# A change to a kernel

A Trainium2 kernel in raw Bass. Each change is traced through the code before it is run; then its result is given, and at the end why.

## The inputs

From the reference program:

~~~python
kernel_name = 'mk_audio_tower_d1_tok_audfeat4096_r4_b67b80'
~~~

The reference program's inputs, by name, type and shape:

~~~text
x: float32 [32, 256, 256]
L0_tok_W_proj: float32 [1024, 1024]
L0_tok_b_proj: float32 [1024]
L0_tok_ln_g: float32 [1024]
L0_tok_ln_b: float32 [1024]
L0_tok_W_wgen: float32 [1024, 40]
L0_tok_b_wgen: float32 [40]
L0_tok_W_ff: float32 [1024, 1024]
L0_tok_b_ff: float32 [1024]
L0_attn_w_qkv: float32 [1536, 1024]
L0_attn_b_qkv: float32 [1536]
L0_attn_w_o: float32 [1024, 512]
L0_attn_b_o: float32 [1024]
L0_ffn_up: float32 [16, 64, 256]
L0_ffn_down: float32 [16, 256, 64]
L0_ffn_perm: int32 [1024]
~~~

## The kernel

This version passes the check below. Parts that the changes do not touch are left out, as marked.

~~~python
import concourse.bass as bass
from concourse import mybir
from contextlib import ExitStack
BATCH, FRAMES, CHANNELS, STRIDE = 32, 256, 256, 4
SEQ = FRAMES // STRIDE
D = CHANNELS * STRIDE
TOKENS = BATCH * SEQ
P = 128
KB = D // P
N = 512
CH = TOKENS // N
TILES = N // P
TAPS, CONV_HEADS = 5, 8
# ... lines 14 to 17 left out
FF_HEADS, FF_IN, FF_MID = 16, 64, 256
FFB = 2 * FF_MID // P
# ... lines 20 to 25 left out
UNITS = TILES * CONV_HEADS
def audio_tower(nc, x_t, w_proj, w_ff, w_gen, w_qkv_t, w_o_t, up, down, vecs, perm, *outs):
# ... lines 28 to 34 left out
    band_s = nc.dram_tensor("band_s", [CH, UNITS * BAND], F32, kind="Internal").ap()
    ctx = ExitStack()
    with ctx:
# ... lines 38 to 40 left out
        def sem(name):
            return ctx.enter_context(nc.semaphore(name))
# ... lines 43 to 126 left out
        up_l = place("up_l", [P, KB, FF_MID], F32R, R1 + 8 * KIB)
        at = R1 + 32 * KIB
        dn_h = place("dn_h", [P, KB * 2 * len(SPLIT), P], F32R, at) if SPLIT else None
        dn_l = place("dn_l", [P, KB * 2 * len(SPLIT), P], F32R, at + 8 * KIB * len(SPLIT)) if SPLIT else None
        dn_f = place("dn_f", [P, KB * 2 * len(PLAIN), P], F32, at + 16 * KIB * len(SPLIT)) if PLAIN else None
        gt = place("gt", [P, FFB, N], F32, R2)
        hg = place("hg", [P, 2 * KB, N], F32, R2 + 16 * KIB)
        dd = place("dd", [P, KB, N], F32, R2 + 48 * KIB)
        xd_h = place("xd_h", [P, KB, N], F32R, E)
        xd_l = place("xd_l", [P, KB, N], F32R, E + 16 * KIB)
        mtd = [place(f"mtd{i}", [P, N], F32, at) for i, at in enumerate((E + 48 * KIB, R2 + 8 * KIB))]
        rtd = [place(f"rtd{i}", [P, N], F32, at) for i, at in enumerate((E + 50 * KIB, R2 + 10 * KIB))]
        bank = [ctx.enter_context(nc.psum_tensor(f"bank{i}", [P, N], F32)) for i in range(8)]
        LN_BANK = 6
        const_ld = sem("const_ld")
        masks_ok = sem("masks_ok")
        stage_ld = [sem(f"stage_ld{i}") for i in range(4)]
        w_hi = sem("w_hi")
        w_lo_v = sem("w_lo_v")
        w_lo_g = sem("w_lo_g")
        wg_ok = sem("wg_ok")
        wg_mm, wg_cent, wg_hi, wg_lo = sem("wg_mm"), sem("wg_cent"), sem("wg_hi"), sem("wg_lo")
        zero_ok, band_zeroed = sem("zero_ok"), [sem(f"band_zeroed{c}") for c in range(CH)]
        a_ld = [sem(f"a_ld{k}") for k in range(KB)]
        a_hi, a_lo, a_used, a_mm, a_ev = (sem(s) for s in ("a_hi", "a_lo", "a_used", "a_mm", "a_ev"))
        a_st = [sem(f"a_st{g}") for g in range(2)]
        ln_pool, ln_mean, ln_d, ln_sq, ln_var, ln_std, ln_rstd = (
            sem(s) for s in ("ln_pool", "ln_mean", "ln_d", "ln_sq", "ln_var", "ln_std", "ln_rstd"))
        st_copied, mean_st, rstd_st = sem("st_copied"), sem("mean_st"), sem("rstd_st")
        b_ld, y_cent = [sem(f"b_ld{n}") for n in range(CH)], sem("y_cent")
        xh_sc, y_scaled, y_b, yr_hi, yr_lo, yr_used, lg_ev, lgt_mm = (
            sem(s) for s in ("xh_sc", "y_scaled", "y_b", "yr_hi", "yr_lo", "yr_used", "lg_ev", "lgt_mm"))
        sm5, exp5, skewed = (sem(s) for s in ("sm5", "exp5", "skewed"))
        band_ld = [sem(f"band_ld{i}") for i in range(2)]
        yt_mm, at_mm, yt_ev, ar_ev = (
            sem(s) for s in ("yt_mm", "at_mm", "yt_ev", "ar_ev"))
        cv_mm, cv_hi, cv_lo, ff_mm, ff_ev, ff_add = (
            sem(s) for s in ("cv_mm", "cv_hi", "cv_lo", "ff_mm", "ff_ev", "ff_add"))
        res_ld = [sem(f"res_ld{i}") for i in range(2)]
        fo_st = [sem(f"fo_st{i}") for i in range(4)]
        c_ld, xc_sc, xc_hi, xc_lo, xc_used = (sem(s) for s in ("c_ld", "xc_sc", "xc_hi", "xc_lo", "xc_used"))
        v_mm, v_ev, qk_mm, q_ev, k_ev = (
            sem(s) for s in ("v_mm", "v_ev", "qk_mm", "q_ev", "k_ev"))
        s_mm, s_masked, s_max, s_sub, s_exp, s_sum, s_rec, s_norm = (
            sem(s) for s in ("s_mm", "s_masked", "s_max", "s_sub", "s_exp", "s_sum", "s_rec", "s_norm"))
        pt_mm, pt0_ev, pt1_ev, pv_mm, vo_ev, vo_st = (
            sem(s) for s in ("pt_mm", "pt0_ev", "pt1_ev", "pv_mm", "vo_ev", "vo_st"))
        vs_ld, vs_hi, vs_lo, vs_used, o_mm, o_ev = (
            sem(s) for s in ("vs_ld", "vs_hi", "vs_lo", "vs_used", "o_mm", "o_ev"))
        o_ld = [[sem(f"o_ld{i}{g}") for g in range(2)] for i in range(2)]
        o_st = [[sem(f"o_st{i}{g}") for g in range(2)] for i in range(2)]
        d_ld, d_cent = [sem(f"d_ld{i}") for i in range(2)], sem("d_cent")
        xd_sc, xd_hi, xd_lo = (sem(s) for s in ("xd_sc", "xd_hi", "xd_lo"))
        g_ld = [[sem(f"g_ld{i}{k}") for k in range(KB)] for i in range(2)]
        d_st = [sem(f"d_st{k}") for k in range(KB)]
        up_mm, gelu_ok, g_hi, g_lo, g_used, d_ev, dn_zero = (
            sem(s) for s in ("up_mm", "gelu_ok", "g_hi", "g_lo", "g_used", "d_ev", "dn_zero"))
        def since(e, s, c, per, k):
            if isinstance(c, int):
                if c * per + k > 0:
                    e.wait_ge(s, c * per + k)
            else:
                e.wait_ge(s, c * per + k)
        def chunks(e, first, last, body):
            body(first)
            if last - first > 1:
                with e.Fori(first + 1, last) as c:
# ... lines 194 to 199 left out
        def weight_units():
# ... lines 201 to 219 left out
            for head in range(0, FF_HEADS, 4):
                src = down[head:head + 4].rearrange("h (b p) d -> p h b d", p=P)
                units.append((src, None, None, "g"))
            for k in range(0, KB, 2):
                src = up[2 * k:2 * k + 4].rearrange("(a s) d m -> (s d) a m", s=2)
                units.append((src, up_h[:, k:k + 2, :], up_l[:, k:k + 2, :], "g"))
            return units
        units = weight_units()
        U_PROJ, U_FF, U_V, U_QK, U_O, U_DN, U_UP, U_END = 0, 16, 32, 40, 56, 64, 68, 72
# ... lines 229 to 234 left out
        def unit_load(e, u):
            if u >= 4:
                who = 0 if units[u - 4][3] == "v" else 1
                e.wait_ge((w_lo_v, w_lo_g)[who], lo_before[who][u - 3])
            src = units[u][0]
            if U_DN <= u < U_UP:
                for i in range(4):
                    e.dma_start(stage[:, u % 4, i * P:(i + 1) * P].rearrange("p (b d) -> p b d", b=2),
                                src[:, i]).then_inc(stage_ld[u % 4], 16)
            else:
                dst = stage[:, u % 4, :]
                if u >= U_UP:
                    for i in range(2):
                        for s in range(2):
                            e.dma_start(stage[64 * s:64 * s + 64, u % 4, i * FF_MID:(i + 1) * FF_MID],
                                        up[4 * (u - U_UP) + 2 * i + s]).then_inc(stage_ld[u % 4], 16)
                else:
                    e.dma_start(dst, src).then_inc(stage_ld[u % 4], 16)
# ... lines 253 to 263 left out
        def dn_part(t, kinds, u, s):
            per = 4 * len(kinds)
            part = t[:, per * (u - U_DN):per * (u - U_DN + 1), :]
            return part.rearrange("p (a s b) (c d) -> p a s b c d", a=2, b=2, c=2)[:, :, kinds.index(s), :, s, :]
# ... lines 268 to 288 left out
        def ln_sum_pool(g, L, blk):
            g.tensor_tensor(acc[:, :], blk(0), blk(1), ALU.add).then_inc(ln_pool, 1)
            for k in range(2, KB):
                since(g, ln_pool, L, 14, k - 1)
                g.tensor_tensor(acc[:, :], acc[:, :], blk(k), ALU.add).then_inc(ln_pool, 1)
# ... lines 294 to 297 left out
        def ln_center_dve(v, L, k, src, dst):
            if k == 0:
                since(v, ln_mean, L, 1, 1)
            v.tensor_tensor(dst, src, bank[LN_BANK][:, :], ALU.subtract).then_inc(ln_d, 1)
# ... lines 302 to 330 left out
        def stat_sum_pool(g, L, k, blk):
            if k > 1:
                since(g, ln_pool, L, 14, k - 1)
            g.tensor_tensor(acc[:, :], blk(0) if k == 1 else acc[:, :], blk(k), ALU.add).then_inc(ln_pool, 1)
# ... lines 335 to 339 left out
        def stat_center(e, L, S, k, src):
# ... lines 341 to 344 left out
            e.tensor_tensor(sq[:, k % 2, :], src, mean_t[:, :], ALU.subtract).then_inc(ln_d, 1)
# ... lines 346 to 373 left out
        def _(sp):
            for k in range(KB):
                unit_load(sp, U_PROJ + k)
# ... lines 377 to 380 left out
            for k in range(KB):
                unit_load(sp, U_PROJ + KB + k)
# ... lines 383 to 389 left out
            for u in range(U_FF, U_FF + 4):
                unit_load(sp, u)
# ... lines 392 to 410 left out
            def b_load(n):
                for g in range(2):
                    sp.wait_ge(a_st[g], 16 * (n + 1))
                if n in (1, 3):
                    sp.wait_ge(a_mm, CH * KB)
                elif n == 2:
                    sp.wait_ge(yt_mm, KB * n)
                sp.dma_start(db[n][:, :, :], h0_s[n]).then_inc(b_ld[n], 16)
                if n < CH - 1:
                    sp.wait_ge(mean_st, 16 * (n + 1))
                    sp.wait_ge(rstd_st, 16 * (n + 1))
                    if n > 0:
                        sp.wait_ge(y_scaled, KB * n)
                    sp.dma_start(mt[:, :], stat_s[n, 0].partition_broadcast(P)).then_inc(b_ld[n], 16)
                    sp.dma_start(rt[:, :], stat_s[n, 1].partition_broadcast(P)).then_inc(b_ld[n], 16)
            def band_skew(n):
                sp.wait_ge(sm5, n * 8 + 8)
                sp.wait_ge(band_zeroed[n], 32)
                dst = band_s[n].rearrange("(u n) -> u n", u=UNITS)[:, 0:P * (P + 1)]
                dst = dst.rearrange("u (t n) -> t u n", t=P)[:, :, 0:TAPS]
                sp.dma_start(dst, wk5[:, :, :]).then_inc(skewed, 16)
            def band_load(n):
                sp.wait_ge(skewed, 16 * (n + 1))
                if n == 0:
                    for c in range(CH):
                        sp.wait_ge(band_zeroed[c], 32)
                elif n == 1:
                    sp.wait_ge(a_mm, CH * KB)
                else:
                    sp.wait_ge(at_mm, n * KB)
                src = band_s[n].rearrange("(u n) -> u n", u=UNITS)[:, TAPS - 1:TAPS - 1 + P * P]
                src = src.rearrange("u (p n) -> p u n", p=P)
                dst = band0 if n == 0 else band
                for i in range(2):
                    part = slice(i * UNITS // 2, (i + 1) * UNITS // 2)
                    sp.dma_start(dst[:, part, :], src[:, part, :]).then_inc(band_ld[i], 16)
            for c in range(CH):
                if c + 1 < CH:
                    a_load(c + 1)
                    band_zero(c + 1)
                if c == CH - 1:
                    b_load(0)
                if c > 0:
                    stat_store(c - 1, 0)
                    stat_store(c - 1, 1)
                    band_skew(c - 1)
                if c == CH - 1:
# ... lines 458 to 468 stand in the diff
                unit_load(sp, u)
            def res_load(c, m):
                if 8 * c + m >= 2:
                    sp.wait_ge(ff_add, 8 * c + m - 1)
                sp.dma_start(res[:, m % 2, :], h0_s[c, :, m * N:(m + 1) * N]).then_inc(res_ld[m % 2], 16)
            def ff_store(c, m):
                sp.wait_ge(ff_add, 8 * c + m + 1)
                sp.dma_start(h1_s[c, :, m * N:(m + 1) * N], fo[m % 4][:, :]).then_inc(fo_st[m % 4], 16)
            def c_load(n):
                if n == 0:
                    sp.wait_ge(yt_mm, KB * (CH - 1))
                else:
                    sp.wait_ge(xc_lo, n * KB)
                for i in range(4):
                    sp.wait_ge(fo_st[i], 16 * 2 * (n + 1))
                sp.dma_start(dc[:, :, :], h1_s[n]).then_inc(c_ld, 16)
            for c in range(CH):
                if c == 1:
                    b_load(2)
                    band_load(2)
                if c == 2:
                    band_skew(3)
                    band_load(3)
                res_load(c, 0)
                res_load(c, 1)
                if c == CH - 1:
                    for u in range(U_V, U_V + 4):
                        unit_load(sp, u)
                for m in range(KB):
                    ff_store(c, m)
# ... lines 499 to 502 left out
            for u in range(U_V + 4, U_QK + 8):
                unit_load(sp, u)
            c_load(1)
            for u in range(U_QK + 8, U_O):
                unit_load(sp, u)
# ... lines 508 to 531 left out
            for c in range(CH):
                if c + 1 == CH:
                    for u in range(U_O, U_O + 4):
                        unit_load(sp, u)
                    vs_load(0)
                for m in range(PAIRS):
# ... lines 538 to 540 left out
                    if c + 1 == CH and m == 0:
                        for u in range(U_O + 4, U_DN):
                            unit_load(sp, u)
                    if c + 1 == CH and m == 1:
                            h2_load(0)
                            for u in range(U_DN, U_UP):
                                unit_load(sp, u)
            vs_load(1)
            h2_load(1)
            for u in range(U_UP, U_END):
                unit_load(sp, u)
# ... lines 552 to 583 left out
        def _(g):
# ... lines 585 to 589 left out
            for s in range(P // SEQ):
                part = slice(s * SEQ, (s + 1) * SEQ)
                g.wait_ge(masks_ok, 8 + 3 * s)
                g.affine_select(out=valid[part, :], in_=valid[part, :], compare_op=ALU.is_ge, fill=0.0,
                                base=1 - TAPS, pattern=[[1, TAPS]], channel_multiplier=1).then_inc(masks_ok, 1)
                g.wait_ge(masks_ok, 9 + 3 * s)
                g.affine_select(out=maskf[part, part], in_=maskf[part, part], compare_op=ALU.is_gt, fill=0.0,
                                base=0, pattern=[[1, SEQ]], channel_multiplier=-1).then_inc(masks_ok, 1)
                g.wait_ge(masks_ok, 10 + 3 * s)
                g.memset(negs[part, part], MASKED).then_inc(masks_ok, 1)
            g.wait_ge(masks_ok, 14)
            g.tensor_copy(masked[:, :], maskf[:, :]).then_inc(masks_ok, 1)
            for part in range(2):
                g.wait_ge(masks_ok, 15 + part)
                g.affine_select(out=fold[:, :], in_=fold[:, :], compare_op=ALU.not_equal, fill=1.0,
                                base=-part * LOGITS, pattern=[[-1, LOGITS]], channel_multiplier=1).then_inc(masks_ok, 1)
# ... lines 606 to 615 left out
            for u in range(U_FF, U_V):
# ... lines 617 to 652 left out
            for part in [x[:, :, :].bitcast(F32) for x in (dn_h, dn_l) if SPLIT] + [dn_f[:, :, :] for _ in PLAIN[:1]]:
                g.memset(part, 0.0).then_inc(dn_zero, 1)
# ... lines 655 to 702 left out
        def _(act):
# ... lines 704 to 722 left out
            def y_high(n, k, src):
                since(act, yr_used, n, 8, k - 1)
                act.activation(yr_h[:, k % 2, :], src[:, k, :], ACT.Copy).then_inc(yr_hi, 1)
            def gate_logits(n):
                since(act, yr_used, n, 8, 8)
                since(act, lgt_mm, n - 1, 1, 1)
                act.activation(lg[:, :], bank[7][0:2 * LOGITS, :], ACT.Copy).then_inc(lg_ev, 1)
            def gate_exp(n):
                since(act, sm5, n, 8, 4)
                act.activation(lg5[:, :, :], lg5[:, :, :], ACT.Exp).then_inc(exp5, 1)
            def turn_evac(n, h):
                since(act, yt_mm, n, 8, h + 1)
                since(act, cv_mm, n, 8, h - 1)
                act.activation(yt[:, h % 2, :], bank[YT_BANK + h % 2][:, :], ACT.Copy).then_inc(yt_ev, 1)
            def conv_high(n, h):
                since(act, cv_mm, n, 8, h + 1)
                act.activation(cv_h[:, h, :], bank[CV_BANK + h % 2][:, :], ACT.Copy).then_inc(cv_hi, 1)
            def ff_relu(c, m):
                since(act, ff_mm, c, 8, m + 1)
                since(act, fo_st[m % 4], c, 32, 16 * (m // 4))
                act.activation(fo[m % 4][:, :], bank[m][:, :], ACT.Relu,
                               bias=vec[:, B_FF + m:B_FF + m + 1]).then_inc(ff_ev, 1)
            def y_base(n, k):
                since(act, y_scaled, n, 8, k + 1)
                act.activation(db[n][:, k, :], db[n][:, k, :], ACT.Identity,
                               bias=vec[:, LN_B + k:LN_B + k + 1]).then_inc(y_b, 1)
            def y_late(k):
                act.wait_ge(yr_lo, 8 * (CH - 1) + k + 1)
                act.activation(db_late[:, k, :], db_late[:, k, :], ACT.Identity, scale=vec[:, LN_G + k:LN_G + k + 1],
                               bias=vec[:, LN_B + k:LN_B + k + 1]).then_inc(y_b, 1)
            def a_stats(n):
                y_high(n, 0, ho)
                y_high(n, 1, ho)
                y_high(n, 2, ho)
                stat_copy_act(act, n, n)
                for k in range(KB):
# ... lines 759 to 765 stand in the diff
                a_evac(c, A_GROUPS[0])
                if c == 0:
# ... lines 768 to 773 stand in the diff
                for k in range(KB - 1 if c + 1 < CH else 0):
                    a_high(c + 1, k)
                if c == CH - 1:
                    for k in range(KB):
                        y_base(0, k)
                a_evac(c, A_GROUPS[2])
                if c + 1 < CH:
                    a_high(c + 1, KB - 1)
            act.wait_ge(const_ld, 32)
            for c in range(CH):
                a_step(c)
            act.wait_ge(a_lo, KB * CH)
            for u in range(U_FF, U_FF + 4):
                unit_hi(act, u)
            for h in range(CONV_HEADS + 1):
                if h < CONV_HEADS:
                    turn_evac(0, h)
                if h > 0:
                    conv_high(0, h - 1)
            for i in range(2):
                act.wait_ge(a_st[i], 16 * CH)
            for u in range(U_FF + 4, U_FF + 8):
                unit_hi(act, u)
            def c_squares(n):
                for k in range(KB):
                    ln_square_act(act, n + CH, k, dc[:, k, :])
            def c_std(n):
                if isinstance(n, int) and n == 0:
                    last = lambda e: None
                else:
                    last = lambda e: since(e, xc_sc, n - 1, 8, 8)
                ln_std_act(act, n + CH, last)
            def xc_high(n, k):
                since(act, xc_sc, n, 8, k + 1)
                released(act, n - 1, k, KB, xc_used, qk_mm)
                act.activation(xc_h[:, k, :], dc[:, k, :], ACT.Copy).then_inc(xc_hi, 1)
            def b_step(c, ahead):
                first = c == 0
                if first:
                    for k in range(KB):
                        y_base(1, k)
                        unit_hi(act, U_FF + 8 + k)
                    act.wait_ge(mean_st, 16 * (CH - 1))
                    act.wait_ge(ln_pool, 14 * (CH - 1))
                if c == 1:
                    ln_std_act(act, CH - 1, lambda e: None)
                    for k in range(KB):
                        act.wait_ge(xh_sc, k + 1)
                        y_high(CH - 1, k, db_late)
                if c == 2:
                    for k in range(KB):
                        y_late(k)
                if not ahead:
                    c_squares(0)
                ff_relu(c, 0)
                ff_relu(c, 1)
                ff_relu(c, 2)
                if first:
# ... lines 832 to 840 stand in the diff
                    for k in range(KB):
                        xc_high(0, k)
                for m in range(3, 6):
                    ff_relu(c, m)
                for h in range(CONV_HEADS + 1):
                    if ahead and h < CONV_HEADS:
                        turn_evac(c + 1, h)
                    if h == CONV_HEADS:
                        ff_relu(c, 6)
                    if ahead and h > 0:
                        conv_high(c + 1, h - 1)
                ff_relu(c, 7)
            for c in range(CH - 1):
                b_step(c, True)
            b_step(CH - 1, False)
            def c_softmax_exp(c, m):
                for j in range(2):
                    since(act, s_sub, c, 8, 2 * m + j + 1)
                    act.activation(pr[:, j, :], pr[:, j, :], ACT.Exp).then_inc(s_exp, 1)
            def c_qk(c, m):
                since(act, qk_mm, c, 8, 2 * m + 1)
                since(act, s_mm, c, 8, 2 * m)
                act.activation(qk[:, 0, :], bank[0][:, :], ACT.Identity,
                               bias=vec[:, B_Q + m:B_Q + m + 1]).then_inc(q_ev, 1)
            def c_pt(c, m, banks=PT_BANK):
                since(act, pt_mm, c, 8, 2 * m + 1)
                since(act, pv_mm, c, 8, 2 * m - 1)
                act.activation(pt[:, 0, :], bank[banks[0]][:, :], ACT.Copy).then_inc(pt0_ev, 1)
            def c_vals(c, m):
                for j in range(2):
                    rowsj = slice(HEAD * j, HEAD * j + HEAD)
# ... lines 872 to 883 left out
            def vs_high(c, ks):
                for k in ks:
                    since(act, vs_ld, c, 16, 16)
                    released(act, c - 1, k, PAIRS, vs_used, o_mm)
                    src = vs0 if c == 0 else vs
                    act.activation(vs_h[:, k, :], src[:, k, :], ACT.Copy).then_inc(vs_hi, 1)
# ... lines 890 to 964 left out
            def gelus(c, a):
                for i in range(FFB):
# ... lines 967 to 993 left out
        def _(v):
# ... lines 995 to 998 left out
            for k in range(KB):
                unit_lo(v, U_PROJ + k)
                a_low(0, k)
            for k in range(KB):
                unit_lo(v, U_PROJ + KB + k)
            v.wait_ge(wg_ok, 16)
            v.wait_ge(const_ld, 32)
            for k in range(KB):
                v.tensor_scalar(out=wgs[:, k, :], in0=wg_raw[:, k, :], scalar1=vec[:, LN_G + k:LN_G + k + 1],
                                scalar2=None, op0=ALU.mult).then_inc(wg_ok, 1)
            v.wait_ge(wg_mm, 1)
            v.tensor_tensor(ccol[0:LOGITS, :], bank[7][0:LOGITS, 64:65], vec[0:LOGITS, B_GEN:B_GEN + 1],
                            ALU.add).then_inc(wg_cent, 1)
            v.wait_ge(wg_ok, 16 + KB)
            v.tensor_tensor(wgs[:, :, :], wgs[:, :, :], bank[7][:, 0:LOGITS].unsqueeze(1).to_broadcast([P, KB, LOGITS]),
                            ALU.subtract).then_inc(wg_cent, 1)
            v.wait_ge(wg_cent, 1)
            v.wait_ge(masks_ok, 17)
            v.tensor_scalar(out=diagc[0:LOGITS, :], in0=ident[0:LOGITS, 0:LOGITS], scalar1=ccol[0:LOGITS, 0:1],
                            scalar2=None, op0=ALU.mult).then_inc(wg_cent, 1)
            v.wait_ge(wg_hi, 1)
            v.tensor_tensor(wg[:, :, 1, :], wgs[:, :, :], wg[:, :, 0, :].bitcast(F32), ALU.subtract).then_inc(wg_lo, 1)
            v.wait_ge(wg_mm, 2)
            v.tensor_scalar(out=c_bc[:, :], in0=bank[7][:, 128:128 + LOGITS], scalar1=float(D), scalar2=None,
                            op0=ALU.mult).then_inc(wg_lo, 1)
            def y_center(n, k):
                if k == 0:
                    v.wait_ge(b_ld[n], 48)
                v.tensor_tensor(db[n][:, k, :], db[n][:, k, :], mt[:, :], ALU.subtract).then_inc(y_cent, 1)
            def y_scale(n, k):
                since(v, y_cent, n, 8, k + 1)
# ... lines 1030 to 1038 stand in the diff
                since(v, yr_used, n, 8, k - 1)
                v.tensor_tensor(yr_l[:, k % 2, :], src[:, k, :], yr_h[:, k % 2, :].bitcast(F32),
                                ALU.subtract).then_inc(yr_lo, 1)
            def gates(n):
                since(v, lgt_mm, n, 1, 1)
                since(v, skewed, n - 1, 16, 16)
                per = [P, UNITS, TAPS]
                tiled = lg5[:, :, :].rearrange("p (h t) k -> p t h k", t=TILES)
                turned = bank[7][:, 0:TILES * LOGITS].rearrange("p (t h k) -> p t h k", t=TILES, h=CONV_HEADS)
                if n < CH - 1:
                    v.wait_ge(ln_rstd, n + 1)
                    v.tensor_tensor(tiled, turned, rstd4[:, :].unsqueeze(2).unsqueeze(3)
                                    .to_broadcast([P, TILES, CONV_HEADS, TAPS]), ALU.mult).then_inc(sm5, 1)
                else:
                    v.tensor_copy(tiled, turned).then_inc(sm5, 1)
                since(v, sm5, n, 8, 1)
                v.wait_ge(wg_lo, 2)
                v.tensor_tensor(tiled, tiled, c_bc[:, :].rearrange("p (h k) -> p h k", k=TAPS).unsqueeze(1)
                                .to_broadcast([P, TILES, CONV_HEADS, TAPS]), ALU.add).then_inc(sm5, 1)
                since(v, sm5, n, 8, 2)
                v.tensor_reduce(mx5[:, :], lg5[:, :, :], AX.X, ALU.max).then_inc(sm5, 1)
                since(v, sm5, n, 8, 3)
                v.tensor_tensor(lg5[:, :, :], lg5[:, :, :], mx5[:, :].unsqueeze(2).to_broadcast(per),
                                ALU.subtract).then_inc(sm5, 1)
                since(v, exp5, n, 1, 1)
                v.tensor_reduce(su5[:, :], lg5[:, :, :], AX.X, ALU.add).then_inc(sm5, 1)
                since(v, sm5, n, 8, 5)
                v.reciprocal(su5[:, :], su5[:, :]).then_inc(sm5, 1)
                v.tensor_tensor(wk5[:, :, :], lg5[:, :, :], valid[:, :].unsqueeze(1).to_broadcast(per),
                                ALU.mult).then_inc(sm5, 1)
                since(v, sm5, n, 8, 7)
# ... lines 1070 to 1190 left out
            def o_low(c, ks):
                for k in ks:
                    since(v, vs_hi, c, 4, k + 1)
                    src = vs0 if c == 0 else vs
                    v.tensor_tensor(vs_l[:, k, :], src[:, k, :], vs_h[:, k, :].bitcast(F32),
# ... lines 1196 to 1282 left out
            def d_add(c, a):
                v.wait_ge(g_used, 32 * c + 4 * a + 4)
                dst = hg[:, hg_block(c) + a, :]
                v.tensor_tensor(dst, bank[4 + a % 2][:, :], dst, ALU.add).then_inc(d_ev, 1)
# ... lines 1287 to 1291 left out
            for s in range(CH * KB):
                c, a = divmod(s, KB)
                parts = [i for i in range(FFB) if i % 2 in SPLIT]
# ... lines 1295 to 1317 left out
        def _(pe):
# ... lines 1319 to 1324 left out
                        since(pe, sm5, c - 1, 8, 1)
                if g == 0:
                    since(pe, a_lo, c, 8, k + 1)
                if isinstance(c, int) and c == 0 and g < 2:
                    wait_units(pe, U_PROJ + KB * g + k + 1)
                for m in ms:
                    cols = slice(m * P, (m + 1) * P)
                    mm = split3(pe, bank[m][:, :], (wp_h[:, k, cols], wp_l[:, k, cols]),
                                (xa_h[:, k, :], xa_l[:, k, :]), k == 0, k == KB - 1)
                    if k == KB - 1:
                        mm.then_inc(a_mm, 1)
                if g == 2 and k < KB - 1:
                    mm.then_inc(a_used, 1)
            def gate_weights():
                pe.wait_ge(wg_ok, 16 + KB)
                pe.wait_ge(masks_ok, 17)
                for k in range(KB):
                    pe.matmul(bank[7][:, 0:LOGITS], mean_w[:, :], wgs[:, k, :], start=k == 0, stop=k == KB - 1)
                for k in range(KB):
                    mm = pe.matmul(bank[7][0:LOGITS, 64:65], wg_raw[:, k, :], vec[:, LN_B + k:LN_B + k + 1],
                                   start=k == 0, stop=k == KB - 1)
                mm.then_inc(wg_mm, 1)
            def gate_bias():
                pe.wait_ge(wg_cent, 3)
                pe.matmul(bank[7][:, 128:128 + LOGITS], mean_w[0:LOGITS, :], diagc[0:LOGITS, :],
                          start=True, stop=True).then_inc(wg_mm, 1)
            def a_step(c):
                for g in range(3):
                    for k in range(KB):
                        if c == 0 and (g, k) == (2, 0):
# ... lines 1355 to 1373 stand in the diff
                if k == 0 and n < CH - 1:
                    pe.wait_ge(a_ev, 8 * (n + 1))
                if k == 0 and n == CH - 1:
                    pe.wait_ge(ff_ev, 8)
                for whole in (True, False) if k == 0 else (False, True):
                    if whole:
                        mm = pe.matmul(bank[7][0:2 * LOGITS, :], wg[:, k, :, :], yr_h[:, k % 2, :],
                                       start=k == 0, stop=k == KB - 1)
                    else:
                        mm = pe.matmul(bank[7][0:LOGITS, :], wg[:, k, 0, :], yr_l[:, k % 2, :],
                                       start=False, stop=False)
                mm.then_inc(yr_used, 1)
            def gate_turn(n):
                since(pe, lg_ev, n, 1, 1)
                for t in range(TILES):
                    mm = pe.matmul(bank[7][:, t * LOGITS:(t + 1) * LOGITS],
                                   lg[:, t * P:(t + 1) * P], fold[0:2 * LOGITS, :], start=True, stop=True)
                mm.then_inc(lgt_mm, 1)
            def turn(n, h):
                if h == 0:
                    pe.wait_ge(y_b, 8 * n + 8)
                if h < 2:
                    if n == 0:
                        pe.wait_ge(a_ev, 8 * CH)
                    else:
                        pe.wait_ge(ff_ev, 8 * (n - 1) + 3 + h)
                else:
                    pe.wait_ge(yt_ev, 8 * n + h - 1)
                y, b = db[n], band0 if n == 0 else band
                for t in range(TILES):
                    mm = pe.transpose(bank[YT_BANK + h % 2][:, t * P:(t + 1) * P], y[:, h, t * P:(t + 1) * P],
                                      ident[:, :])
                mm.then_inc(yt_mm, 1)
                if h % 4 == 0:
                    since(pe, band_ld[h // 4], n, 16, 16)
                if h >= 2:
                    since(pe, ar_ev, n, 8, h - 1)
                for t in range(TILES):
                    mm = pe.transpose(bank[AT_BANK + h % 2][:, t * P:(t + 1) * P], b[:, h * TILES + t, :],
                                      ident[:, :])
                mm.then_inc(at_mm, 1)
            def conv(n, h):
                if h < 2:
                    since(pe, ff_ev, n - 1, 8, 5 + h)
                if h >= 2:
                    since(pe, cv_lo, n, 8, h - 1)
                since(pe, yt_ev, n, 8, h + 1)
                since(pe, ar_ev, n, 8, h + 1)
                for t in range(TILES):
                    cols = slice(t * P, (t + 1) * P)
                    mm = pe.matmul(bank[CV_BANK + h % 2][:, cols], yt[:, h % 2, cols], ar[:, h % 2, cols],
                                   start=True, stop=True)
                mm.then_inc(cv_mm, 1)
            def ff_group(c, g, k):
                ms = A_GROUPS[g]
                if g == 0:
                    since(pe, cv_lo, c, 8, k + 1)
                if isinstance(c, int) and c == 0 and g < 2:
                    wait_units(pe, U_FF + KB * g + k + 1)
                for m in ms:
                    cols = slice(m * P, (m + 1) * P)
                    mm = split3(pe, bank[m][:, :], (wf_h[:, k, cols], wf_l[:, k, cols]),
                                (cv_h[:, k, :], cv_l[:, k, :]), k == 0, k == KB - 1)
                    if k == KB - 1:
                        mm.then_inc(ff_mm, 1)
            def b_step(c, ahead):
                LATE = CH - 1
                for i in range(2 * KB):
                    if c == 0 and i == 12:
                        ln_mean_pe(pe, LATE)
                    if c == 1 and i == 1:
                        pe.wait_ge(ff_ev, 8)
                        ln_var_pe(pe, LATE)
                    if not ahead and i == 1:
                        pe.wait_ge(ff_ev, 8 * (CH - 1))
                        ln_mean_pe(pe, CH)
                    if not ahead and i == 9:
                        ln_var_pe(pe, CH)
# ... lines 1452 to 1458 stand in the diff
                if c == 0:
                    pe.wait_ge(ln_d, 8 * CH)
                elif c == 1:
                    pe.wait_ge(ln_std, CH)
                    pe.wait_ge(sm5, 8 * LATE + 1)
                elif ahead:
                    pe.wait_ge(ff_ev, 8 * c)
                else:
                    pe.wait_ge(ln_std, CH + 1)
                for k in range(KB):
                    ff_group(c, 2, k)
                    if ahead:
                        if k + 1 < KB:
                            turn(c + 1, k + 1)
                        conv(c + 1, k)
            for c in range(CH):
                a_step(c)
            turn(0, 0)
            for h in range(CONV_HEADS):
                if h + 1 < CONV_HEADS:
                    turn(0, h + 1)
                conv(0, h)
            for c in range(CH - 1):
                b_step(c, True)
            b_step(CH - 1, False)
            def c_values(c, ts, beside=None):
                if isinstance(c, int) and c == 0:
                    pe.wait_ge(ff_ev, 8 * CH)
                elif 2 in ts:
                    since(pe, pt0_ev, c - 1, 4, 4)
# ... lines 1489 to 1635 left out
            def ff_up(c, a, blk):
                if blk == 0:
                    since(pe, xd_lo, c, 8, a + 1)
                since(pe, gelu_ok, c, 32, 4 * a + 2 * blk - 2)
                cols = slice(blk * P, (blk + 1) * P)
                halves = [slice(FF_IN * j, FF_IN * (j + 1)) for j in range(2)]
                passes = ((up_h, xd_h), (up_h, xd_l), (up_l, xd_h))
                for n, (w, x) in enumerate(passes):
                    for j, r in enumerate(halves):
                        mm = pe.matmul(bank[2 * blk + j][:, :], w[r, a, cols], x[r, a, :],
                                       start=n == 0, stop=n == len(passes) - 1)
                mm.then_inc(up_mm, 2)
            def ff_down(c, a, i):
                head, blk = i % 2, i // 2
                if i == 0 and 8 * c + a > 1:
                    pe.wait_ge(d_ev, 8 * c + a - 1)
                o = bank[4 + a % 2][:, :]
                if head in SPLIT:
                    pe.wait_ge(g_lo, halves_done(8 * c + a, i))
                    n = 2 * len(SPLIT) * a + 2 * SPLIT.index(head) + blk
                    mm = split3(pe, o, (dn_h[:, n, :], dn_l[:, n, :]), (g_h[:, i, :], g_l[:, i, :]),
                                i == 0, i == FFB - 1)
                else:
                    pe.wait_ge(gelu_ok, 32 * c + 4 * a + i + 1)
                    n = 2 * len(PLAIN) * a + 2 * PLAIN.index(head) + blk
                    mm = pe.matmul(o, dn_f[:, n, :], gt[:, i, :], start=i == 0, stop=i == FFB - 1)
                mm.then_inc(g_used, 1)
            pe.wait_ge(o_ev, 8 * (CH - 1) + 4)
            wait_units(pe, U_END)
            for blk in range(2):
                if blk == VAR_BANK // 2:
                    pe.wait_ge(ln_std, 3 * CH - 1)
                ff_up(0, 0, blk)
# ... lines 1669 to 1679 stand in the diff
                    stat_var_pe(pe, 3 * CH - 1, 2 * CH - 2)
A_GROUPS = [(0, 1, 2), (3, 4, 5), (6, 7)]
YT_BANK, AT_BANK, CV_BANK = 0, 2, 4
PT_BANK, PT_LAST = (2, 3), ((6, 3), (6, 7))
SUM_SPLIT = 5
VAR_BANK = 3
XD_FIRST = {0: (2, 3), 1: (4, 5), 2: (6, 7)}
SPLIT, PLAIN = (), (0, 1)
DN_PARTS = 2 * (len(SPLIT) > 0) + (len(PLAIN) > 0)
PREP_AFTER, STAT_FROM, GATHER_AFTER = 3, 5, 4
def halves_done(s, i):
    return 2 * len(SPLIT) * s + len(SPLIT) * (i // 2) + SPLIT.index(i % 2) + 1
def hg_block(n):
    return (n + 1) % 2 * KB
def kernel(**inputs):
    import numpy as np
    import concourse.bacc as bacc
    from concourse.bass_utils import run_bass_kernel_spmd
    a = {k: np.asarray(v) for k, v in inputs.items()}
    def cols(v):
        return v.reshape(-1, P).T
    arrays = {
        "x_t": a["x"].reshape(TOKENS, D).T,
        "w_proj": a["L0_tok_W_proj"],
        "w_ff": a["L0_tok_W_ff"],
        "w_gen": a["L0_tok_W_wgen"],
        "w_qkv_t": a["L0_attn_w_qkv"].T,
        "w_o_t": a["L0_attn_w_o"].T,
        "up": a["L0_ffn_up"],
        "down": a["L0_ffn_down"],
# ... lines 1710 to 1726 left out
~~~

## The check

Each version is built for the chip and then run in the instruction-level simulator with its race detector on. The run must end, and the outputs must be finite and agree with the reference within bounds. A version can fail by a data race, a semaphore race, a deadlock, NaN or inf, wrong values, a read of memory that it has not written, or a refusal by the build. The simulator fills memory that was never written with NaN and refuses most reads of bytes that still belong to an earlier tile. The race detector takes semaphore waits and drains, with what follows from them, as order. Queue order serves between TensorE's matmuls and transposes, except in the row-tile case below; on another engine it does not order a compute instruction's write after an earlier compute instruction's read, whatever the distance. It also counts as data races, when nothing orders them, two engines on one PSUM bank and 32-partition quadrant, reads included; two matmuls from different row tiles of one tiling mode into one bank and quadrant; and two Pool instructions in which different Q7 cores both read or both write the same 16 partitions, the cores being counted from each operand's start partition. A wait on an engine's compute instruction covers its earlier compute instructions. Most reads of SBUF or PSUM bytes last written under another tensor's name are refused, padding included.

## Change 1, to the kernel above

~~~diff
--- before.py
+++ after.py
@@ -458,11 +458,9 @@
                     band_load(0)
                 a_store(c, 0)
                 a_store(c, 1)
-            for u in range(U_FF + 4, U_FF + 8):
-                unit_load(sp, u)
+            b_load(1)
             band_load(1)
-            b_load(1)
-            for u in range(U_FF + 8, U_FF + 12):
+            for u in range(U_FF + 4, U_FF + 12):
                 unit_load(sp, u)
             b_load(3)
             for u in range(U_FF + 12, U_V):
@@ -759,7 +757,6 @@
                     stat_square_act(act, n, k)
                     if k + 3 < KB:
                         y_high(n, k + 3, ho)
-                gate_logits(n)
             def a_step(c):
                 if c > 0:
                     a_stats(c - 1)
@@ -768,6 +765,7 @@
                     act.wait_ge(wg_cent, 2)
                     act.activation(wg[:, :, 0, :], wgs[:, :, :], ACT.Copy).then_inc(wg_hi, 1)
                 else:
+                    gate_logits(c - 1)
                     stat_std_act(act, c - 1)
                     gate_exp(c - 1)
                 a_evac(c, A_GROUPS[1])
@@ -832,9 +830,11 @@
                     for k in range(KB):
                         ln_square_act(act, CH - 1, k, db_late[:, k, :])
                 if c == 1:
-                    for k in range(KB):
+                    for k in range(4):
                         y_base(2, k)
                     gate_logits(CH - 1)
+                    for k in range(4, KB):
+                        y_base(2, k)
                     gate_exp(CH - 1)
                 if not ahead:
                     c_std(0)
@@ -1030,9 +1030,10 @@
                 v.scalar_tensor_tensor(out=db[n][:, k, :], in0=db[n][:, k, :], scalar=vec[:, LN_G + k:LN_G + k + 1],
                                        in1=rt[:, :], op0=ALU.mult, op1=ALU.mult).then_inc(y_scaled, 1)
             def y_prep(n):
+                y_center(n, 0)
                 for k in range(KB):
-                    y_center(n, k)
-                for k in range(KB):
+                    if k + 1 < KB:
+                        y_center(n, k + 1)
                     y_scale(n, k)
             def y_low(n, k, src):
                 since(v, yr_hi, n, 8, k + 1)
@@ -1355,19 +1356,19 @@
                             pe.wait_ge(wg_lo, 2)
                         a_group(c, g, k)
                         if c == 0:
-                            if (g, k) == (0, 7):
+                            if (g, k) == (1, 0):
                                 gate_weights()
-                            if (g, k) == (1, 3):
+                            if (g, k) == (1, 6):
                                 gate_bias()
                             continue
-                        if g == 0:
-                            gate_block(c - 1, k)
+                        if 0 <= KB * g + k - 2 < KB:
+                            gate_block(c - 1, KB * g + k - 2)
                         if (g, k) == (0, 2):
                             pe.wait_ge(a_ev, 8 * c)
                             stat_mean_pe(pe, c - 1)
-                        if (g, k) == (1, 1):
+                        if (g, k) == (1, 3):
                             stat_var_pe(pe, c - 1, c - 1)
-                        if (g, k) == (1, 2):
+                        if (g, k) == (1, 4):
                             gate_turn(c - 1)
             def gate_block(n, k):
                 since(pe, yr_lo, n, 8, k + 1)
@@ -1452,7 +1453,7 @@
                     ff_group(c, i // KB, i % KB)
                     if c == 1 and 0 <= i - 5 < KB:
                         gate_block(LATE, i - 5)
-                    if c == 1 and i == 13:
+                    if c == 1 and i == 14:
                         gate_turn(LATE)
                 if ahead:
                     turn(c + 1, 0)
@@ -1669,11 +1670,11 @@
             pe.wait_ge(o_ev, 8 * CH)
             for s in range(CH * KB):
                 c, a = divmod(s, KB)
-                for blk in range(2):
-                    if s + 1 < CH * KB:
+                if s + 1 < CH * KB:
+                    for blk in range(2):
                         ff_up((s + 1) // KB, (s + 1) % KB, blk)
-                    ff_down(c, a, 2 * blk)
-                    ff_down(c, a, 2 * blk + 1)
+                for i in range(FFB):
+                    ff_down(c, a, i)
                 if s == 1:
                     stat_mean_pe(pe, 3 * CH - 1)
                 if s == STAT_FROM + KB - 1:
~~~

### Trace

1. Hunks in order.
- SP, after its phase-A loop: `b_load(1)` (`db[1]`, `mt`, `rt`, `b_ld[1]`) and `band_load(1)` (`band`, `band_ld`) now precede the loads of U_FF+4..U_FF+11 (`stage`, `stage_ld`, waits on `w_lo_v`/`w_lo_g`).
- Activation, phase A: `gate_logits` (bank 7 to `lg`, `lg_ev`) leaves the end of `a_stats` and follows `a_evac(c, A_GROUPS[0])`.
- Activation, `b_step(1)`: `gate_logits(CH - 1)` moves between `y_base(2, 3)` and `y_base(2, 4)`.
- Vector, `y_prep`: centers run one block ahead of scales (`db[n]`, `y_cent`, `y_scaled`).
- TensorE, phase A: `gate_weights` to (1,0), `gate_bias` to (1,6), gate blocks to flat indices 2..9, variance to (1,3), turn to (1,4) (banks 6, 7).
- TensorE, `b_step(1)`: `gate_turn(LATE)` from i=13 to i=14.
- TensorE, phase D: both `ff_up` halves precede the four `ff_down` (banks 0..3 and 4/5).

2. SP progress. Can the early `b_load(1)` block on something that the postponed units feed? It waits `a_st` 32, `a_mm` 32, `mean_st` and `rstd_st` 32, `y_scaled` 8. Of the weight units, `a_mm` 32 needs only those of the projection. `y_scaled` 8 comes from Vector. Activation runs `y_base(0, k)`, which waits for it, inside `a_step(3)`, before any `unit_hi` of FF units. A Vector `unit_lo` of U_FF+4 placed ahead of `y_scale(0)` would therefore have been stuck already. `band_load(1)` waits `skewed` 32 and `a_mm` 32; `band_skew(1)` was issued at c=2. No cycle forms.

3. SP data. `b_load(1)` overwrites `mt` and `rt`, read by chunk 0. `sp.wait_ge(y_scaled, KB * n)` is 8 and covers the `rt` reads. `y_scale(0, 7)` waits `y_cent` 8, so the `mt` reads are covered too. `db[1]` and `band` keep the wait on `a_mm` 32, which closes TensorE reads and, through `a_lo`, the conversions feeding them. Their placement is left out, so what else those bytes held cannot be read off.

4. Were the removed unit waits carrying order for `band_ld`? `band_load(0)` is issued at c=3, `band_load(1)` after the two `a_store(3, ·)`. `turn(0, 0)` waits `band_ld[0]` 16, `turn(0, 4)` waits `band_ld[1]` 16. Nothing printed between the loads waits for the first one's landing: `a_mm` 32 and `y_scaled` 8 do not involve `band_ld`. The Trainium skill's DMA page warns that two transfers in flight on one semaphore can fill each other's count. Formerly the loads of U_FF+4..7 stood between, waiting for low parts of U_FF..U_FF+3. Activation makes their high parts before `turn_evac(0, 0)`, so the printed lines do not require these waits to follow `turn(0, 4)`. Only a Vector or Pool order in left-out lines could have made them do so. This remains open: visible exposure exists, but the change is not shown to create it.

5. `gate_logits` in phase A, take c=1, n=0. `a_evac(1, (0,1,2))` now overwrites `ho` blocks before the wait for `yr_used` 8. Is Vector's `y_low` still reading them? The last `y_high(0, 7)` in `a_stats` waits `yr_used` 6. That means gate blocks 0..5 ran, each after `yr_lo`, so `y_low` of blocks 0..5 and the `y_high` reads behind them are finished. Blocks 0..2 are safe. Blocks 6 and 7 are still readable, but groups 1 and 2 are evacuated after `gate_logits` and its wait for 8. The squares of all eight blocks, which follow the centers, are also in `a_stats`.

6. Progress in phase A, c=1. TensorE index 2 runs block 0, then the mean. `y_high(0, 2)` needs `yr_used` 1, from index 2. The mean releases the centers and squares; `y_high(3)` needs `yr_used` 2, from index 3; `y_high(7)` needs 6, from index 7, which is (0,7). `a_mm` for group 0 is incremented in that index's `a_group`, so `a_evac` proceeds. Blocks 6 and 7 run at (1,0) and (1,1), giving `yr_used` 8 and so `lg_ev`. Variance at (1,3) waits on squares already issued; the turn at (1,4) waits `lg_ev` 1. Activation then meets `stat_std_act` and `gate_exp(0)`, after (1,3) and (1,4). For c=3 the `yr_used` values shift by 16. A block now stands behind up to two more `a_lo` waits. The matching `a_high` calls all precede `a_stats`, but Vector's `a_low` position is left out.

7. Bank 7 in phase A. Block 0 waits `a_ev` 8(n+1), the previous evacuation. The turn waits `lg_ev`, closing Activation's read. Group 2 overwrites bank 7 after `since(pe, sm5, c - 1, 8, 1)`, Vector's first read of the turned values. At (1,2) and (1,3) the groups use banks 3..5. The index range 2..9 gives k=0..7 exactly, so `start` and `stop` still occur once each.

8. Chunk 0 weights. `gate_weights` at (1,0) follows a wait for one second-half projection unit. Vector does all of those `unit_lo` before waiting `wg_mm` 1, so it does not hold TensorE. `gate_bias` at (1,6) waits `wg_cent` 3, reached after `wg_mm` 1 without `wg_mm` 2. Vector then reads and posts `wg_lo` 2, which (2,0) awaits. Activation's `wg_cent` 2 wait follows group 0 evacuation, whose matmuls precede (1,0). Vector's bank 7 reads ahead of `gate_bias` are closed by `wg_cent` 3.

9. Late gate. Blocks run at i=5..12 and the turn at i=14, after `yr_used` 32. Activation posts `lg_ev` 4 after four `y_base(2, k)`. `turn(2, 0)` waits `y_b` 24, now completed after `gate_logits`; `gate_logits` does not wait on that turn. `b_load(2)` waits `yt_mm` 16, already past. Bank 7 is reused in group 2 only after `sm5` 25.

10. `y_prep`. Order is center 0, center 1, scale 0, and so on to center 7, scale 6, scale 7. Scale k waits `y_cent` 8n+k+1, the count through center k. Block addresses are distinct, so running ahead is harmless; `b_ld[n]` 48 is awaited at center 0.

11. Phase D, s=0: `ff_up(0, 1, 0)` waits `gelu_ok` 2 and blk 1 waits 4, so banks 0..3 are read out before overwriting. GELU of step 0 needs `up_mm` from the preamble. At s=1 it needs `up_mm` from s=0 and, for `gt` reuse, at most `ff_down` of s=0, already issued. `ff_down(s, 0)` waits `d_ev` s-1, from an earlier step. At s=31 the ups are skipped. GELU's exact waits are left out; needing `g_used` of its own step would be required to make a cycle.

12. Weighing. Every count and bank closes on printed lines except the `band_ld` overlap of step 4, whose former order, if any, sits in left-out lines; a semaphore race is the leading alternative. The riskiest access otherwise is `a_evac` over `ho` ahead of `gate_logits`, closed by `since(act, yr_used, n, 8, k - 1)` in `y_high(n, 7)`. The forecast is a pass, with moderate confidence.

Verdict before the run: it passes the check (chance of passing: 60 in 100).

### Result

The version failed with a semaphore race.

~~~text
SemaphoreRace: SP (I-312) increments semaphore 160:band_ld0 from 16 to 32 and is not ordered after PE (I-6469)'s wait for it >= 16, which can be met by SP (I-295) (incremented it to 16) and also by this update: on hardware the wait may pass after either.
~~~

## Trying a fix

Step 4 found this. SP (I-312) is the first `band_load(1)` transfer, SP (I-295) the first of `band_load(0)`, and PE (I-6469) the `band_ld[0]` wait in `turn(0, 0)`. `band_ld[1]` has the same exposure. SP must await both landings before reloading; later loads have `at_mm`.

~~~diff
--- before.py
+++ after.py
@@ -437,4 +437,6 @@
                 elif n == 1:
                     sp.wait_ge(a_mm, CH * KB)
+                    for i in range(2):
+                        sp.wait_ge(band_ld[i], 16)
                 else:
                     sp.wait_ge(at_mm, n * KB)
~~~

Both increments from 16 to 32 now follow the increments that the TensorE waits for 16 count, which makes them safe whichever side runs first. The first transfers were issued earlier and need nothing further from SP, so the waits cannot deadlock. The remaining risk is a data race of the early `b_load(1)` or `band_load(1)` over bytes whose placement is left out, or another fault of change 1 hidden so far. A pass is likely. Chance of passing: 77 in 100.

The patched version passed the check.

The run confirms that the two waits for `band_ld[i]` 16 close the race on both halves and that no further fault shows; the patched version was not run on a chip. The patch cures the fault. It gives up having both band loads in flight, and the unit loads behind them on SP also queue behind the wait. Separate semaphores for even and odd chunks, named at the increment and at the wait in `turn`, with the wait's count reduced to the loads on that semaphore, would keep that overlap.

## Why change 1 failed

For a wait for at least a count, an increment that it did not count, and that could help to meet it in place of one that it counted, must be ordered after the wait or after the increments that it counted. The message and the semaphore rule decide this case. Formerly the loads of U_FF+4 to U_FF+7 stood between the two band loads with their `w_lo_v`/`w_lo_g` waits; these likely carried the order, but the remaining link is not printed.

The Trainium skill's DMA page says that completions of two DMAs in flight can mix in one count, so a chip could transpose `band0` before it has landed (not run).

The trace in hindsight. Step 4 reached the place and misjudged it: "This remains open: visible exposure exists, but the change is not shown to create it." It had already noted that nothing printed between the two loads waits for the first to land. It then weighed whether the old unit waits had given the order, although only the new version had to be judged.

The printed code closes most of that: `skewed` 32 comes from skews issued before `band_load(0)`, `a_mm` 32 precedes `turn(0, 0)` in TensorE's program, and `y_scaled` 8 is needed by `y_base(0, k)`, whose `y_b` 8 that turn awaits before its band wait. None of these three follows the band wait or the landing of the first load. The waits of `a_store(3, ·)`, which also stands between the two loads, are left out; the message shows that they do not give the order either.

Step 12 then called a semaphore race "the leading alternative" while forecasting a pass, though no line closed it. Its claim that "Every count and bank closes on printed lines except the `band_ld` overlap" is also too wide: step 6 left the position of `a_low`, and step 11 the exact waits of GELU, to lines that are left out. Step 2's progress check stands, but absence of a cycle says nothing about this order.

To carry over. When a change moves a DMA earlier past other waits on its queue, check that each increment of a reused semaphore is still ordered after the consumer's wait for the previous count, or after the increments which that wait counts; if no wait left in front of it gives either order, the count can be met by either transfer.
